# A change to a kernel

A Trainium2 kernel in Tile for eight cores. Each change is traced through the code before it is run; then its result is given, and at the end why.

## The inputs

From the reference program:

~~~python
kernel_name = 'mk_xattn_ffn_d1_seqx_r4_3297f5'
~~~

The reference program's inputs, by name, type and shape, before any split over the cores:

~~~text
x: bfloat16 [32, 256, 256]
ctx_1024: bfloat16 [32, 77, 256]
L0_xattn_Wq: bfloat16 [256, 256]
L0_xattn_bq: bfloat16 [256]
L0_xattn_Wk: bfloat16 [256, 256]
L0_xattn_bk: bfloat16 [256]
L0_xattn_Wv: bfloat16 [256, 256]
L0_xattn_bv: bfloat16 [256]
L0_xattn_Wo: bfloat16 [256, 256]
L0_xattn_bo: bfloat16 [256]
L0_ffn_w1_w: bfloat16 [1024, 256]
L0_ffn_w1_s: bfloat16 [1024]
L0_ffn_w2_w: bfloat16 [1024, 256]
L0_ffn_w2_s: bfloat16 [1024]
L0_ffn_h1_w: bfloat16 [1024, 1024]
L0_ffn_h1_s: bfloat16 [1024]
L0_ffn_h2_w: bfloat16 [1024, 1024]
L0_ffn_h2_s: bfloat16 [1024]
L0_ffn_w3_w: bfloat16 [256, 1024]
L0_ffn_w3_s: bfloat16 [256]
~~~

## The kernel

This version passes the check below.

~~~python
from concourse import mybir
import concourse.bass as bass
AF = mybir.ActivationFunctionType
ALU = mybir.AluOpType
BF = mybir.dt.bfloat16
F32 = mybir.dt.float32
I32 = mybir.dt.int32
AX = mybir.AxisListType
ALL = ("core_a", "core_b", "hbm")
P = 128
NB = 4
TK = 77
H = 8
NEG = -1.0e30
EPS = 1e-5
SCALE = 32.0 ** -0.5
def input_shard_spec():
    return {
        "x": (ALL, None, None),
        "ctx_1024": (ALL, None, None),
        "L0_ffn_w1_w": (ALL, None),
        "L0_ffn_w1_s": (ALL,),
        "L0_ffn_w2_w": (ALL, None),
        "L0_ffn_w2_s": (ALL,),
        "L0_ffn_h1_w": (ALL, None),
        "L0_ffn_h1_s": (ALL,),
        "L0_ffn_h2_w": (ALL, None),
        "L0_ffn_h2_s": (ALL,),
        "L0_ffn_w3_w": (None, ALL),
    }
def _merge(main, side, ratio):
    acc = 0.0
    for _ in main:
        acc += ratio
        while acc >= 1.0 and side is not None:
            acc -= 1.0
            if next(side, "end") == "end":
                side = None
    if side is not None:
        for _ in side:
            pass
def _chain(*gs):
    for g in gs:
        yield from g
def _zip(*gs):
    gs = list(gs)
    while gs:
        for g in list(gs):
            if next(g, "end") == "end":
                gs.remove(g)
            else:
                yield
def _run(g, n=None):
    while n is None or n > 0:
        if next(g, "end") == "end":
            return
        if n is not None:
            n -= 1
def kernel(tc, ins, outs):
    nc = tc.nc
    out = outs[0]
    x_in = ins["x"]
    ctx_in = ins["ctx_1024"]
    NT = 2 * NB
    with (
        tc.sbuf_pool(name="const", bufs=1) as cp,
        tc.sbuf_pool(name="work", bufs=2) as wp,
        tc.psum_pool(name="psf", bufs=4) as psf,
        tc.psum_pool(name="pss", bufs=2) as pss,
        tc.psum_pool(name="pst", bufs=2) as pst,
    ):
        ENG = mybir.EngineType
        order = tc.manual_schedule(engines={ENG.PE, ENG.Activation, ENG.DVE, ENG.Pool})
        order.__enter__()
        nc.scalar.preload_act_table_set("natural_log_exp_and_others")
        xs = cp.tile([P, NB, 2, 256], BF, name="xs")
        cx = cp.tile([TK, NB, 256], BF, name="cx")
        wn = {n: cp.tile([P, 2, 256], BF, name="n_" + n) for n in ("Wq", "Wk", "Wv", "Wo")}
        bias = cp.tile([P, 2, 2], BF, name="bias")
        bo = cp.tile([P, 256], BF, name="bo")
        bv = cp.tile([TK, 256], BF, name="bv")
        sc = cp.tile([P, 6], BF, name="sc")
        wnat = cp.tile([P, 2560], BF, name="wnat")
        w3nat = cp.tile([P, 2, P], BF, name="w3nat")
        offs = {"w1": (0, 256), "w2": (256, 256), "h1": (512, 1024), "h2": (1536, 1024)}
        ident = cp.tile([P, P], BF, name="ident")
        nc.vector.memset(ident[:], 1.0)
        nc.gpsimd.affine_select(out=ident[:], in_=ident[:], pattern=[[-1, P]], compare_op=ALU.is_equal,
                                fill=0.0, base=0, channel_multiplier=1)
        def ldw(e, n):
            e.dma_start(out=wn[n][:], in_=ins["L0_xattn_" + n].rearrange("(t p) d -> p t d", p=P))
        def ldf(e, n):
            o, w = offs[n]
            e.dma_start(out=wnat[:, o:o + w], in_=ins[f"L0_ffn_{n}_w"][:])
        def lds(e, n):
            i = list(offs).index(n)
            e.dma_start(out=sc[:, i:i + 1], in_=ins[f"L0_ffn_{n}_s"].rearrange("(p o) -> p o", o=1))
        nc.sync.dma_start(out=xs[:, 0], in_=x_in[0].rearrange("(t p) d -> p t d", p=P))
        ldw(nc.scalar, "Wk")
        nc.sync.dma_start(out=cx[:], in_=ctx_in.rearrange("b k d -> k b d"))
        ldw(nc.scalar, "Wq")
        ldf(nc.sync, "w1")
        ldf(nc.sync, "w2")
        lds(nc.sync, "w1")
        lds(nc.sync, "w2")
        ldf(nc.sync, "h1")
        ldw(nc.sync, "Wv")
        ldw(nc.sync, "Wo")
        ldf(nc.sync, "h2")
        nc.sync.dma_start(out=w3nat[:], in_=ins["L0_ffn_w3_w"].rearrange("(t p) i -> p t i", p=P))
        nc.sync.dma_start(out=xs[:, 1:NB], in_=x_in[1:NB].rearrange("b (t p) d -> p b t d", p=P))
        for i, n in enumerate(("bk", "bq")):
            nc.gpsimd.dma_start(out=bias[:, i], in_=ins["L0_xattn_" + n].rearrange("(t p) -> p t", p=P))
        lds(nc.gpsimd, "h1")
        lds(nc.gpsimd, "h2")
        w12a = cp.tile([P, 8, 4, P], BF, name="w12a")
        h1a = cp.tile([P, 8, 8, P], BF, name="h1a")
        h2a = cp.tile([P, 8, 8, P], BF, name="h2a")
        w3a = cp.tile([P, 8, 256], BF, name="w3a")
        oall = cp.tile([P, NT, 8, 256], BF, name="oall")
        groups = [list(range(8))]
        NSEND = 6
        coll_cm = tc.collective(replica_groups=groups, shared_outs=[w12a[:], h1a[:], h2a[:], w3a[:], oall[:]],
                                sems=4 + NSEND)
        coll = coll_cm.__enter__()
        kflat = cp.tile([P, NB, 8 * TK], BF, name="kblk")
        kblk = kflat[:].rearrange("p b (m j k) -> p b m j k", m=2, j=4)
        nc.vector.memset(kflat[:, 0].bitcast(I32), 0)
        mask = cp.tile([P, 4, TK], BF, name="mask")
        nc.vector.memset(mask[:], 0.0)
        vext = cp.tile([TK, NB, H, 33], BF, name="vext")
        nc.vector.memset(vext[:, :, :, 32:33], 1.0)
        epst = cp.tile([P, 1], F32, name="epst")
        nc.vector.memset(epst[:], EPS)
        biasf = cp.tile([P, 2, 2], F32, name="biasf")
        nc.vector.memset(kflat[:, 1:NB].bitcast(I32), 0)
        def ln_rstd(srcs, act):
            return ln_fin(ln_stats(srcs), len(srcs), act)
        def behind(inst, first):
            tc.add_manual_dep(inst.ins, first.ins.name,
                              mybir.DependencyInfo(mybir.DependencyClass.NoSync, mybir.DependencyReason.DATA),
                              reason="engine order")
        def ln_stats(srcs, after=None):
            n = len(srcs)
            st = wp.tile([P, n, 6], F32, name=f"st{n}", bufs=4)
            mv = wp.tile([P, n, 2], F32, name=f"mv{n}", bufs=4)
            for i, s_ in enumerate(srcs):
                bi = nc.vector.bn_stats(out=st[:, i], in_=s_)
                if after is not None:
                    behind(bi, after)
                nc.vector.bn_aggr(out=mv[:, i], in_=st[:, i])
            return mv
        def ln_fin(mv, n, act):
            y = wp.tile([P, n], I32, name=f"y{n}", bufs=4)
            yf = y[:].bitcast(F32)
            a = wp.tile([P, n], F32, name=f"a{n}", bufs=4)[:]
            if act:
                nc.scalar.activation(out=a, in_=mv[:, :, 1], func=AF.Ln, bias=epst[:])
                nc.scalar.activation(out=yf, in_=a, func=AF.Exp, scale=-0.5)
            else:
                e = nc.gpsimd
                v = wp.tile([P, n], F32, name=f"v{n}", bufs=4)[:]
                e.tensor_scalar(out=v, in0=mv[:, :, 1], scalar1=EPS, scalar2=None, op0=ALU.add)
                e.tensor_scalar(out=y[:], in0=v.bitcast(I32), scalar1=-0.5, scalar2=1597463007.0,
                                op0=ALU.mult, op1=ALU.add)
                for _ in range(2):
                    e.tensor_tensor(out=a, in0=yf, in1=yf, op=ALU.mult)
                    e.tensor_tensor(out=a, in0=a, in1=v, op=ALU.mult)
                    e.tensor_scalar(out=a, in0=a, scalar1=-0.5, scalar2=1.5, op0=ALU.mult, op1=ALU.add)
                    e.tensor_tensor(out=yf, in0=a, in1=yf, op=ALU.mult)
            return mv, yf
        def ln_apply(dst, src, mvy, i):
            mv, yf = mvy
            return nc.vector.tensor_scalar(out=dst, in0=src, scalar1=mv[:, i, 0:1], scalar2=yf[:, i:i + 1],
                                    op0=ALU.subtract, op1=ALU.mult)
        def evac(e, dst, src):
            if e is nc.scalar:
                nc.scalar.copy(out=dst, in_=src)
            else:
                return nc.vector.tensor_copy(out=dst, in_=src)
        def transp2(dst, src, eng):
            ps = pst.tile([P, 2, P], BF, name="pT", tag="t")
            for k in range(2):
                nc.tensor.transpose(ps[:, k], src[:, k * P:(k + 1) * P], ident[:])
            return evac(eng, dst, ps[:])
        wT = {n: cp.tile([P, 2, 256], BF, name="t_" + n) for n in wn}
        wt_ps = {}
        def wtrans(n, ev=True):
            ps = psf.tile([P, 2, 256], BF, name="pWT", tag="f")
            for t in range(2):
                for k in range(2):
                    nc.tensor.transpose(ps[:, k, t * P:(t + 1) * P], wn[n][:, t, k * P:(k + 1) * P], ident[:])
            wt_ps[n] = ps
            if ev:
                wt_evac(n)
        def wt_evac(n):
            nc.scalar.copy(out=wT[n][:], in_=wt_ps[n][:])
        cT = cp.tile([P, 2, NB, TK], BF, name="cT")
        def ctx_T(b0, n, eng):
            pc = psf.tile([P, 2, NB, 80], BF, name="pc", tag="f")
            for i in range(n):
                for k in range(2):
                    nc.tensor.transpose(pc[:, k, i, 0:TK], cx[:, b0 + i, k * P:(k + 1) * P], ident[0:TK, 0:TK])
            evac(eng, cT[:, :, b0:b0 + n], pc[:, :, 0:n, 0:TK])
        def kproj(b0, n, m, eng):
            pk = psf.tile([P, NB, TK], F32, name="pk", tag="f")
            for k in range(2):
                nc.tensor.matmul(pk[:, 0:n], wT["Wk"][:, k, m * P:(m + 1) * P], cT[:, k, b0:b0 + n],
                                 start=k == 0, stop=k == 1)
            for j in range(4):
                r = slice(32 * j, 32 * j + 32)
                if eng is nc.scalar:
                    nc.scalar.activation(out=kblk[r, b0:b0 + n, m, j, :], in_=pk[r, 0:n], func=AF.Identity,
                                         bias=biasf[r, 0, m:m + 1])
                else:
                    nc.vector.tensor_scalar(out=kblk[r, b0:b0 + n, m, j, :], in0=pk[r, 0:n],
                                            scalar1=biasf[r, 0, m:m + 1], scalar2=None, op0=ALU.add)
        def vproj(b):
            pv = psf.tile([TK, 256], F32, name="pv", tag="f")
            for k in range(2):
                nc.tensor.matmul(pv[:], cT[:, k, b], wT["Wv"][:, k], start=k == 0, stop=k == 1)
            nc.vector.tensor_tensor(
                out=vext[:, b, :, 0:32], in0=pv[:].rearrange("p (h d) -> p h d", d=32),
                in1=bv[:].rearrange("p (h d) -> p h d", d=32), op=ALU.add)
        xb = cp.tile([P, NT, 256], F32, name="xb")
        x1s, xT1s = {}, {}
        def resid(e, ts, after=None):
            for t in ts:
                i = e.tensor_tensor(out=xb[:, t], in0=xs[:, t // 2, t % 2], in1=bo[:], op=ALU.add)
                if after is not None:
                    behind(i, after)
        def s_xhat(st, t, mvy, i):
            st["xh"] = wp.tile([P, 256], BF, name="xh", bufs=3)
            ln_apply(st["xh"][:], xs[:, t // 2, t % 2], mvy, i)
        def s_xT(st, t):
            st["xT"] = wp.tile([P, 2, P], BF, name="xT", bufs=3)
            transp2(st["xT"][:], st["xh"], nc.vector)
        def s_q(st, t):
            pq = pst.tile([P, 2, P], F32, name="pq", tag="t")
            for m in range(2):
                for k in range(2):
                    nc.tensor.matmul(pq[:, m], wT["Wq"][:, k, m * P:(m + 1) * P], st["xT"][:, k],
                                     start=k == 0, stop=k == 1)
            st["qT"] = wp.tile([P, 2, P], BF, name="qT", bufs=3)
            nc.vector.tensor_tensor(out=st["qT"][:], in0=pq[:],
                                    in1=biasf[:, 1].unsqueeze(2).to_broadcast([P, 2, P]), op=ALU.add)
        def s_S(st, t, m):
            b = t // 2
            if m == 0:
                st["Sm"] = wp.tile([P, H, TK], BF, name="Sm", bufs=3)
                st["Pm"] = wp.tile([P, H, TK], BF, name="Pm", bufs=3)
            S = pss.tile([P, 4, TK], F32, name="S")
            hs = slice(4 * m, 4 * m + 4)
            pe_mask = t == 0
            if pe_mask:
                nc.tensor.matmul(S[:], ident[:], mask[:], start=True, stop=False)
            nc.tensor.matmul(S[:], st["qT"][:, m], kflat[:, b, 4 * TK * m:4 * TK * (m + 1)], start=not pe_mask, stop=True)
            if t % 2 == 0 and not pe_mask:
                nc.vector.tensor_tensor(out=S[:], in0=S[:], in1=mask[:], op=ALU.add)
            st["S", m] = S
        def s_mx(st, m):
            st["mx", m] = wp.tile([P, 4, 1], F32, name="mx", bufs=4)
            nc.vector.tensor_reduce(out=st["mx", m][:, :, 0], in_=st["S", m][:], axis=AX.X, op=ALU.max)
        def s_sub(st, m):
            nc.vector.tensor_tensor(out=st["Sm"][:, 4 * m:4 * m + 4], in0=st["S", m][:],
                                    in1=st["mx", m][:].to_broadcast([P, 4, TK]), op=ALU.subtract)
        def s_exp(st, h0, h1):
            nc.scalar.activation(out=st["Pm"][:, h0:h1], in_=st["Sm"][:, h0:h1], func=AF.Exp, scale=SCALE)
        def s_PT(st, t, m, eng=None):
            if m == 0:
                st["PT"] = wp.tile([TK, H, P], BF, name="PT", bufs=3)
            hs = slice(4 * m, 4 * m + 4)
            pP = pst.tile([TK, 4, P], BF, name="pP", tag="t")
            for h in range(4):
                nc.tensor.transpose(pP[:, h], st["Pm"][:, 4 * m + h], ident[:])
            evac(eng or (nc.vector if m else nc.scalar), st["PT"][:, hs], pP[:])
        def s_PV(st, t):
            s_PV1(st, t)
            s_PV2(st)
        def s_PV1(st, t):
            pO = pst.tile([P, H, 33], F32, name="pO", tag="t")
            for h in range(H):
                nc.tensor.matmul(pO[:, h], st["PT"][:, h], vext[:, t // 2, h], start=True, stop=True)
            st["pO"] = pO
        def s_PV2(st):
            pO = st["pO"]
            rz = wp.tile([P, H, 1], F32, name="rz", bufs=3)
            nc.vector.reciprocal(out=rz[:], in_=pO[:, :, 32:33])
            st["O"] = wp.tile([P, H, 32], BF, name="O", bufs=3)
            nc.vector.tensor_tensor(out=st["O"][:], in0=pO[:, :, 0:32], in1=rz[:].to_broadcast([P, H, 32]), op=ALU.mult)
        def s_OT(st, t):
            st["OT"] = wp.tile([P, 2, P], BF, name="OT", bufs=3)
            transp2(st["OT"][:], st["O"][:].rearrange("p h d -> p (h d)"), nc.scalar)
        def s_Wo(st, t):
            py = pst.tile([P, 256], F32, name="py", tag="t")
            for k in range(2):
                nc.tensor.matmul(py[:], st["OT"][:, k], wT["Wo"][:, k], start=k == 0, stop=k == 1)
            st["py"] = py
        def s_x1(st, t):
            x1s[t] = wp.tile([P, 256], F32, name="x1", bufs=6)
            nc.vector.tensor_tensor(out=x1s[t][:], in0=st["py"][:], in1=xb[:, t], op=ALU.add)
        def s_x1hat(st, t, mvy, i):
            st["xh1"] = wp.tile([P, 256], BF, name="xh1", bufs=3)
            return ln_apply(st["xh1"][:], x1s[t][:], mvy, i)
        def ln_in(ts):
            return ln_fin(ln_stats([xs[:, t // 2, t % 2] for t in ts]), len(ts), False)
        sts = [{} for _ in range(NT)]
        def pre_ln(ts):
            mvy = ln_in(ts)
            yield
            yield
            yield
            for i, t in enumerate(ts):
                s_xhat(sts[t], t, mvy, i)
                yield
        def pre_q(ts):
            for f in (s_xT, s_q):
                for t in ts:
                    f(sts[t], t)
                    yield
        def att2(ts, dsts, fill):
            both = [(sts[t], t) for t in ts]
            for m in range(2):
                for st, t in both:
                    s_S(st, t, m)
                    s_mx(st, m)
                    s_sub(st, m)
                    yield
            yield
            for st, t in both:
                s_exp(st, 0, H)
            yield
            for m in range(2):
                for st, t in both:
                    s_PT(st, t, m)
                    yield
            for f in (s_PV, s_OT):
                for st, t in both:
                    f(st, t)
                    yield
            for st, t in both:
                s_Wo(st, t)
                s_x1(st, t)
                yield
            mvy2 = ln_rstd([x1s[t][:] for t in ts], False)
            yield
            yield from fill
            for i, (st, t) in enumerate(both):
                s_x1hat(st, t, mvy2, i)
            yield
            for (st, t), d in zip(both, dsts):
                transp2(d, st["xh1"], nc.vector)
                yield
        cur = {}
        def f_in(ts, n_fill=0):
            N = len(ts) * P
            G = 512 // N
            xT1 = xT1s[ts]
            hT = wp.tile([P, 8, N], BF, name="hT", tag="hg", bufs=6)
            cur[ts] = hT
            for mp in range(8 // G):
                p1 = psf.tile([P, G, N], F32, name="p1", tag="f")
                p2 = psf.tile([P, G, N], F32, name="p2", tag="f")
                for pp, w0 in ((p1, 0), (p2, 2)):
                    for i in range(G):
                        for k in range(2):
                            nc.tensor.matmul(pp[:, i], w12a[:, G * mp + i, w0 + k], xT1[:, k], start=k == 0, stop=k == 1)
                    if w0 == 0:
                        th = wp.tile([P, G, N], BF, name="th", tag="th", bufs=3)
                        nc.scalar.activation(out=th[:], in_=p1[:], func=AF.Tanh, scale=0.5)
                        yield
                u = wp.tile([P, G, N], F32, name="u", tag="u", bufs=3)
                nc.vector.scalar_tensor_tensor(out=u[:], in0=th[:], scalar=1.0, in1=p1[:], op0=ALU.add, op1=ALU.mult)
                nc.vector.tensor_tensor(out=hT[:, G * mp:G * mp + G], in0=u[:], in1=p2[:], op=ALU.mult)
                yield
            if n_fill > 0:
                yield
        def f_hid(ts, wa):
            N = len(ts) * P
            G = 512 // N
            src = cur[ts]
            g = wp.tile([P, 8, N], BF, name="g", tag="hg", bufs=6)
            for mp in range(8 // G):
                p1 = psf.tile([P, G, N], F32, name="p1", tag="f")
                for i in range(G):
                    for k in range(8):
                        nc.tensor.matmul(p1[:, i], wa[:, G * mp + i, k], src[:, k], start=k == 0, stop=k == 7)
                        if (i * 8 + k + 1) * N % 1024 == 0 and (i, k) != (G - 1, 7):
                            yield
                nc.scalar.activation(out=g[:, G * mp:G * mp + G], in_=p1[:], func=AF.Gelu)
                yield
            cur[ts] = g
        sem_i = [4]
        ov = out.rearrange("(r q) t d -> r q t d", r=8).rearrange("r q (t p) d -> (q t) p r d", p=P)
        def f_out(ts):
            n = len(ts)
            ob = wp.tile([P, n, 256], BF, name=f"ob{n}")
            p3 = psf.tile([P, 2, 256], F32, name="p3", tag="f")
            src = cur[ts]
            for i, t in enumerate(ts):
                for k in range(8):
                    nc.tensor.matmul(p3[:, i], src[:, k, i * P:(i + 1) * P], w3a[:, k], start=k == 0, stop=k == 7)
                nc.vector.tensor_tensor(out=ob[:, i], in0=p3[:, i], in1=x1s[t][:], op=ALU.add)
                yield
            recv = coll.sems[sem_i[0]]
            sem_i[0] += 1
            dst = oall[:, ts[0]:ts[0] + n]
            inc = coll.remote_dma_broadcast_einops(dst, ob[:], remote_sem=recv, repeat="R p t f -> S p t R f")
            coll.wait_inc(recv, inc, acquire=[dst])
            for t in ts:
                nc.sync.dma_start(out=ov[t], in_=oall[:, t])
        diag = cp.tile([P, 6, P], BF, name="diag")
        mine = []
        def mk_diag(e, i, n, f=None):
            e.tensor_tensor(out=diag[:, i:i + n], in0=ident[:].unsqueeze(1).to_broadcast([P, n, P]),
                            in1=sc[:, i:i + n].unsqueeze(2).to_broadcast([P, n, P]), op=ALU.mult)
        def shard_T(i, o, nblk, mt, m0, eng):
            ps = psf.tile([P, nblk, P], F32, name="pw", tag="f")
            for k in range(nblk):
                s_ = wnat[:, o + k * P:o + (k + 1) * P] if i < 4 else w3nat[:, k]
                d_ = i + k if i == 4 else (i + k // 2 if i == 0 else i)
                nc.tensor.matmul(ps[:, k], s_, diag[:, d_], start=True, stop=True)
            if eng is None:
                nc.scalar.copy(out=mt[:, 0:2], in_=ps[:, 0:2])
                nc.scalar.mul(out=mt[:, 2:4], in_=ps[:, 2:4], mul=0.5)
            else:
                evac(eng, mt[:, m0:m0 + nblk], ps[:])
        mt12 = cp.tile([P, 4, P], BF, name="mine12")
        mth1 = cp.tile([P, 8, P], BF, name="mineh1")
        mth2 = cp.tile([P, 8, P], BF, name="mineh2")
        mt3 = cp.tile([P, 2, P], BF, name="mine3")
        def send(pi, dst, mt):
            if pi < 3:
                inc = coll.remote_dma_broadcast_einops(dst[:], mt[:], remote_sem=coll.sems[pi], repeat="R p k f -> S p R k f")
            else:
                inc = coll.remote_dma_broadcast_einops(dst[:], mt[:].rearrange("p k f -> p (k f)"),
                                                       remote_sem=coll.sems[pi], repeat="R p f -> S p R f")
            mine.append((pi, inc, dst))
        def xT1_for(ts):
            tl = wp.tile([P, 2, len(ts) * P], BF, name=f"xT1_{len(ts)}", bufs=4)
            xT1s[ts] = tl
            return [tl[:, :, i * P:(i + 1) * P] for i in range(len(ts))]
        (d1,) = xT1_for((1,))
        (d0,) = xT1_for((0,))
        A, B = {}, {}
        mvA = ln_stats([xs[:, 0, 1]])
        mvB = ln_stats([xs[:, 0, 0]])
        wtrans("Wk", False)
        ctx_T(0, 1, nc.vector)
        yA = ln_fin(mvA, 1, True)
        yB = ln_fin(mvB, 1, True)
        wt_evac("Wk")
        s_xhat(A, 1, yA, 0)
        s_xhat(B, 0, yB, 0)
        nc.vector.tensor_copy(out=biasf[:, 0], in_=bias[:, 0])
        wtrans("Wq")
        s_xT(A, 1)
        mk_diag(nc.gpsimd, 0, 2)
        mk_diag(nc.gpsimd, 2, 1)
        kproj(0, 1, 0, nc.vector)
        kproj(0, 1, 1, nc.scalar)
        nc.vector.tensor_copy(out=biasf[:, 1], in_=bias[:, 1])
        nc.gpsimd.affine_select(out=mask[:], in_=mask[:], pattern=[[0, 4], [-1, TK]], compare_op=ALU.is_ge,
                                fill=NEG, base=0, channel_multiplier=1)
        nc.gpsimd.dma_start(out=bv[:], in_=ins["L0_xattn_bv"][:].partition_broadcast(TK))
        s_q(A, 1)
        s_xT(B, 0)
        shard_T(0, 0, 4, mt12, 0, None)
        send(0, w12a, mt12)
        nc.gpsimd.dma_start(out=bo[:], in_=ins["L0_xattn_bo"][:].partition_broadcast(P))
        nc.gpsimd.dma_start(out=sc[:, 4:6], in_=ins["L0_ffn_w3_s"].rearrange("(t p) -> p t", p=P))
        mk_diag(nc.gpsimd, 3, 1)
        resid(nc.gpsimd, (1, 0))
        s_S(A, 1, 0)
        s_S(A, 1, 1)
        s_mx(A, 0)
        s_mx(A, 1)
        s_sub(A, 0)
        s_sub(A, 1)
        wtrans("Wv")
        s_exp(A, 0, 4)
        s_exp(A, 4, 8)
        s_q(B, 0)
        vproj(0)
        s_PT(A, 1, 0)
        s_PT(A, 1, 1)
        mv23 = ln_stats([xs[:, 1, 0], xs[:, 1, 1]])
        wtrans("Wo")
        shard_T(2, 512, 4, mth1, 0, nc.scalar)
        s_PV(A, 1)
        shard_T(2, 1024, 4, mth1, 4, nc.scalar)
        send(1, h1a, mth1)
        mk_diag(nc.gpsimd, 4, 2)
        s_S(B, 0, 0)
        s_OT(A, 1)
        y23 = ln_fin(mv23, 2, True)
        s_xhat(sts[2], 2, y23, 0)
        s_mx(B, 0)
        s_S(B, 0, 1)
        s_sub(B, 0)
        s_Wo(A, 1)
        s_x1(A, 1)
        mvA = ln_stats([x1s[1][:]])
        s_mx(B, 1)
        s_exp(B, 0, 4)
        yA = ln_fin(mvA, 1, True)
        s_sub(B, 1)
        s_x1hat(A, 1, yA, 0)
        s_xhat(sts[3], 3, y23, 1)
        s_exp(B, 4, 8)
        nc.scalar.preload_act_table_set("gelu_and_others")
        shard_T(3, 1536, 4, mth2, 0, nc.scalar)
        gate = transp2(d1, A["xh1"], nc.vector)
        s_PT(B, 0, 0, nc.vector)
        s_PT(B, 0, 1, nc.vector)
        shard_T(3, 2048, 4, mth2, 4, nc.scalar)
        send(2, h2a, mth2)
        shard_T(4, 0, 2, mt3, 0, nc.scalar)
        send(3, w3a, mt3)
        for pi, inc, dst in mine:
            coll.wait_inc(coll.sems[pi], inc, acquire=[dst[:]])
        resid(nc.gpsimd, range(2, 4))
        f1 = f_in((1,))
        s_PV(B, 0)
        _run(f1, 2)
        s_OT(B, 0)
        _run(f1, 1)
        s_Wo(B, 0)
        _run(f1, 1)
        s_x1(B, 0)
        yB = ln_rstd([x1s[0][:]], False)
        resid(nc.gpsimd, range(4, NT))
        pq = pre_q((2, 3))
        ctx_T(1, 3, nc.scalar)
        _run(pq, 1)
        kproj(1, 3, 0, nc.scalar)
        vproj(1)
        f1 = f_hid((1,), h1a)
        _run(f1, 1)
        _run(pq, 1)
        _run(f1, 1)
        kproj(1, 3, 1, nc.vector)
        _run(f1, 1)
        s_x1hat(B, 0, yB, 0)
        _run(f1, 1)
        _run(pq, 1)
        _run(f1, 2)
        transp2(d0, B["xh1"], nc.vector)
        _run(pq, 1)
        _run(f1)
        def v23():
            vproj(2)
            yield
            vproj(3)
            yield
        d = xT1_for((2, 3))
        _merge(_chain(f_in((0,), 1), f_hid((1,), h2a), f_hid((0,), h1a), f_hid((0,), h2a),
                      f_out((1,)), f_out((0,))), _chain(att2((2, 3), d, v23()), pre_ln((4, 5))), 1.0)
        d = xT1_for((4, 5))
        _merge(_chain(f_in((2, 3), 1), f_hid((2, 3), h1a), f_hid((2, 3), h2a), f_out((2, 3))),
               _chain(pre_q((4, 5)), att2((4, 5), d, pre_ln((6, 7)))), 0.85)
        d = xT1_for((6,)) + xT1_for((7,))
        _merge(_chain(f_in((4, 5), 1), f_hid((4, 5), h1a), f_hid((4, 5), h2a), f_out((4, 5))),
               _chain(pre_q((6, 7)), att2((6, 7), d, iter((0, 0, 0)))), 0.75)
        _run(_chain(f_in((6,)), f_hid((6,), h1a), f_in((7,)), f_hid((6,), h2a), f_hid((7,), h1a), f_out((6,)),
                    f_hid((7,), h2a), f_out((7,))))
        order.__exit__(None, None, None)
        coll_cm.__exit__(None, None, None)
~~~

## The check

Each version is built for the chip and then run in the instruction-level simulator with its race detector on. The run must end, and the outputs must be finite and agree with the reference within bounds. A version can fail by a data race, a semaphore race, a deadlock, NaN or inf, wrong values, a read of memory that it has not written, or a refusal by the build. The simulator fills memory that was never written with NaN and refuses most reads of bytes that still belong to an earlier tile. Tile gives a tile its slot at its first write; tiles of one tag take their slots in the order in which the code first writes them, while other ready work may be reordered; a deadlock over slots is found when the kernel is built.

## Change 1, to the kernel above

~~~diff
--- before.py
+++ after.py
@@ -305,54 +305,8 @@
         def ln_in(ts):
             return ln_fin(ln_stats([xs[:, t // 2, t % 2] for t in ts]), len(ts), False)
         sts = [{} for _ in range(NT)]
-        def pre_ln(ts):
-            mvy = ln_in(ts)
-            yield
-            yield
-            yield
-            for i, t in enumerate(ts):
-                s_xhat(sts[t], t, mvy, i)
-                yield
-        def pre_q(ts):
-            for f in (s_xT, s_q):
-                for t in ts:
-                    f(sts[t], t)
-                    yield
-        def att2(ts, dsts, fill):
-            both = [(sts[t], t) for t in ts]
-            for m in range(2):
-                for st, t in both:
-                    s_S(st, t, m)
-                    s_mx(st, m)
-                    s_sub(st, m)
-                    yield
-            yield
-            for st, t in both:
-                s_exp(st, 0, H)
-            yield
-            for m in range(2):
-                for st, t in both:
-                    s_PT(st, t, m)
-                    yield
-            for f in (s_PV, s_OT):
-                for st, t in both:
-                    f(st, t)
-                    yield
-            for st, t in both:
-                s_Wo(st, t)
-                s_x1(st, t)
-                yield
-            mvy2 = ln_rstd([x1s[t][:] for t in ts], False)
-            yield
-            yield from fill
-            for i, (st, t) in enumerate(both):
-                s_x1hat(st, t, mvy2, i)
-            yield
-            for (st, t), d in zip(both, dsts):
-                transp2(d, st["xh1"], nc.vector)
-                yield
         cur = {}
-        def f_in(ts, n_fill=0):
+        def f_in(ts, by_tanh=False):
             N = len(ts) * P
             G = 512 // N
             xT1 = xT1s[ts]
@@ -361,19 +315,26 @@
             for mp in range(8 // G):
                 p1 = psf.tile([P, G, N], F32, name="p1", tag="f")
                 p2 = psf.tile([P, G, N], F32, name="p2", tag="f")
+                th = wp.tile([P, G, N], BF, name="th", tag="th", bufs=3)
+                cuts = [(0, G)] if mp < 8 // G - 1 else [(0, G // 2), (G // 2, G)]
                 for pp, w0 in ((p1, 0), (p2, 2)):
                     for i in range(G):
                         for k in range(2):
                             nc.tensor.matmul(pp[:, i], w12a[:, G * mp + i, w0 + k], xT1[:, k], start=k == 0, stop=k == 1)
                     if w0 == 0:
-                        th = wp.tile([P, G, N], BF, name="th", tag="th", bufs=3)
-                        nc.scalar.activation(out=th[:], in_=p1[:], func=AF.Tanh, scale=0.5)
+                        for c0, c1 in cuts:
+                            nc.scalar.activation(out=th[:, c0:c1], in_=p1[:, c0:c1], func=AF.Tanh if by_tanh else AF.Silu,
+                                                 scale=0.5 if by_tanh else 1.0)
                         yield
-                u = wp.tile([P, G, N], F32, name="u", tag="u", bufs=3)
-                nc.vector.scalar_tensor_tensor(out=u[:], in0=th[:], scalar=1.0, in1=p1[:], op0=ALU.add, op1=ALU.mult)
-                nc.vector.tensor_tensor(out=hT[:, G * mp:G * mp + G], in0=u[:], in1=p2[:], op=ALU.mult)
-                yield
-            if n_fill > 0:
+                if by_tanh:
+                    u = wp.tile([P, G, N], F32, name="u", tag="u", bufs=2)
+                    nc.vector.scalar_tensor_tensor(out=u[:], in0=th[:], scalar=1.0, in1=p1[:], op0=ALU.add, op1=ALU.mult)
+                    nc.vector.scalar_tensor_tensor(out=hT[:, G * mp:G * mp + G], in0=u[:], scalar=0.5, in1=p2[:],
+                                                   op0=ALU.mult, op1=ALU.mult)
+                else:
+                    for c0, c1 in cuts:
+                        nc.vector.tensor_tensor(out=hT[:, G * mp + c0:G * mp + c1], in0=th[:, c0:c1], in1=p2[:, c0:c1],
+                                                op=ALU.mult)
                 yield
         def f_hid(ts, wa):
             N = len(ts) * P
@@ -420,11 +381,7 @@
                 s_ = wnat[:, o + k * P:o + (k + 1) * P] if i < 4 else w3nat[:, k]
                 d_ = i + k if i == 4 else (i + k // 2 if i == 0 else i)
                 nc.tensor.matmul(ps[:, k], s_, diag[:, d_], start=True, stop=True)
-            if eng is None:
-                nc.scalar.copy(out=mt[:, 0:2], in_=ps[:, 0:2])
-                nc.scalar.mul(out=mt[:, 2:4], in_=ps[:, 2:4], mul=0.5)
-            else:
-                evac(eng, mt[:, m0:m0 + nblk], ps[:])
+            evac(eng, mt[:, m0:m0 + nblk], ps[:])
         mt12 = cp.tile([P, 4, P], BF, name="mine12")
         mth1 = cp.tile([P, 8, P], BF, name="mineh1")
         mth2 = cp.tile([P, 8, P], BF, name="mineh2")
@@ -465,7 +422,7 @@
         nc.gpsimd.dma_start(out=bv[:], in_=ins["L0_xattn_bv"][:].partition_broadcast(TK))
         s_q(A, 1)
         s_xT(B, 0)
-        shard_T(0, 0, 4, mt12, 0, None)
+        shard_T(0, 0, 4, mt12, 0, nc.scalar)
         send(0, w12a, mt12)
         nc.gpsimd.dma_start(out=bo[:], in_=ins["L0_xattn_bo"][:].partition_broadcast(P))
         nc.gpsimd.dma_start(out=sc[:, 4:6], in_=ins["L0_ffn_w3_s"].rearrange("(t p) -> p t", p=P))
@@ -484,7 +441,6 @@
         vproj(0)
         s_PT(A, 1, 0)
         s_PT(A, 1, 1)
-        mv23 = ln_stats([xs[:, 1, 0], xs[:, 1, 1]])
         wtrans("Wo")
         shard_T(2, 512, 4, mth1, 0, nc.scalar)
         s_PV(A, 1)
@@ -493,8 +449,6 @@
         mk_diag(nc.gpsimd, 4, 2)
         s_S(B, 0, 0)
         s_OT(A, 1)
-        y23 = ln_fin(mv23, 2, True)
-        s_xhat(sts[2], 2, y23, 0)
         s_mx(B, 0)
         s_S(B, 0, 1)
         s_sub(B, 0)
@@ -506,63 +460,117 @@
         yA = ln_fin(mvA, 1, True)
         s_sub(B, 1)
         s_x1hat(A, 1, yA, 0)
-        s_xhat(sts[3], 3, y23, 1)
+        mv23 = ln_stats([xs[:, 1, 0], xs[:, 1, 1]])
         s_exp(B, 4, 8)
-        nc.scalar.preload_act_table_set("gelu_and_others")
-        shard_T(3, 1536, 4, mth2, 0, nc.scalar)
-        gate = transp2(d1, A["xh1"], nc.vector)
+        transp2(d1, A["xh1"], nc.vector)
+        y23 = ln_fin(mv23, 2, True)
+        nc.scalar.preload_act_table_set("silu_and_others")
         s_PT(B, 0, 0, nc.vector)
         s_PT(B, 0, 1, nc.vector)
-        shard_T(3, 2048, 4, mth2, 4, nc.scalar)
+        def arrived(n):
+            for pi, inc, dst in mine[:n]:
+                coll.wait_inc(coll.sems[pi], inc, acquire=[dst[:]])
+            del mine[:n]
+        arrived(2)
+        f1 = f_in((1,))
+        _run(f1, 1)
+        shard_T(3, 1536, 4, mth2, 0, nc.scalar)
+        s_PV(B, 0)
+        _run(f1, 1)
+        shard_T(3, 2048, 4, mth2, 4, nc.vector)
         send(2, h2a, mth2)
-        shard_T(4, 0, 2, mt3, 0, nc.scalar)
-        send(3, w3a, mt3)
-        for pi, inc, dst in mine:
-            coll.wait_inc(coll.sems[pi], inc, acquire=[dst[:]])
-        resid(nc.gpsimd, range(2, 4))
-        f1 = f_in((1,))
-        s_PV(B, 0)
-        _run(f1, 2)
         s_OT(B, 0)
         _run(f1, 1)
         s_Wo(B, 0)
+        shard_T(4, 0, 2, mt3, 0, nc.scalar)
+        send(3, w3a, mt3)
         _run(f1, 1)
+        arrived(2)
         s_x1(B, 0)
         yB = ln_rstd([x1s[0][:]], False)
-        resid(nc.gpsimd, range(4, NT))
-        pq = pre_q((2, 3))
+        resid(nc.gpsimd, range(2, NT))
+        for i in range(2):
+            s_xhat(sts[2 + i], 2 + i, y23, i)
         ctx_T(1, 3, nc.scalar)
-        _run(pq, 1)
+        s_xT(sts[2], 2)
         kproj(1, 3, 0, nc.scalar)
+        s_xT(sts[3], 3)
         vproj(1)
         f1 = f_hid((1,), h1a)
-        _run(f1, 1)
-        _run(pq, 1)
-        _run(f1, 1)
+        _run(f1, 2)
         kproj(1, 3, 1, nc.vector)
+        s_q(sts[2], 2)
         _run(f1, 1)
         s_x1hat(B, 0, yB, 0)
         _run(f1, 1)
-        _run(pq, 1)
+        s_q(sts[3], 3)
         _run(f1, 2)
         transp2(d0, B["xh1"], nc.vector)
-        _run(pq, 1)
         _run(f1)
-        def v23():
-            vproj(2)
-            yield
-            vproj(3)
-            yield
+        def place(main, items):
+            items = sorted(items, key=lambda it: it[0])
+            n = 0
+            for _ in main:
+                while items and items[0][0] <= n:
+                    items.pop(0)[1]()
+                n += 1
+            for _, f in items:
+                f()
+        def on(f, *a):
+            return lambda: f(*a)
+        kept = {}
+        def it_ln1(ts, n0, n1):
+            def a():
+                kept[ts] = ln_in(ts)
+            def b():
+                for i, t in enumerate(ts):
+                    s_xhat(sts[t], t, kept[ts], i)
+            return [(n0, a), (n1, b)]
+        def it_q(ts, n):
+            c, d = ts
+            return [(n, on(s_xT, sts[c], c)), (n + 1, on(s_xT, sts[d], d)),
+                    (n + 3, on(s_q, sts[c], c)), (n + 4, on(s_q, sts[d], d))]
+        def it_S(ts, ns):
+            def f(t, m):
+                s_S(sts[t], t, m)
+                s_mx(sts[t], m)
+                s_sub(sts[t], m)
+            return [(n, on(f, t, m)) for n, (m, t) in zip(ns, [(m, t) for m in range(2) for t in ts])]
+        def it_rest(ts, ds, n_exp, n_pt, n_pv, n_ot, n_wo, n_hat):
+            a, b = ts
+            def ex():
+                for t in ts:
+                    s_exp(sts[t], 0, H)
+            def wo(t):
+                s_Wo(sts[t], t)
+                s_x1(sts[t], t)
+            def nrm():
+                kept[ts, 1] = ln_rstd([x1s[t][:] for t in ts], False)
+            def hat():
+                for i, t in enumerate(ts):
+                    s_x1hat(sts[t], t, kept[ts, 1], i)
+            r = [(n_exp, ex)]
+            r += [(n_pt + i, on(s_PT, sts[t], t, m)) for i, (m, t) in enumerate([(m, t) for m in range(2) for t in ts])]
+            for n, f in ((n_pv, s_PV), (n_ot, s_OT)):
+                r += [(n, on(f, sts[a], a)), (n + 1, on(f, sts[b], b))]
+            r += [(n_wo, on(wo, a)), (n_wo + 1, on(wo, b)), (n_wo + 2, nrm), (n_hat, hat)]
+            r += [(n_hat + 1 + i, on(transp_x1, ds[i], sts[t])) for i, t in enumerate(ts)]
+            return r
+        def transp_x1(dst, st):
+            return transp2(dst, st["xh1"], nc.vector)
         d = xT1_for((2, 3))
-        _merge(_chain(f_in((0,), 1), f_hid((1,), h2a), f_hid((0,), h1a), f_hid((0,), h2a),
-                      f_out((1,)), f_out((0,))), _chain(att2((2, 3), d, v23()), pre_ln((4, 5))), 1.0)
+        place(_chain(f_in((0,), True), f_hid((1,), h2a), f_hid((0,), h1a), f_hid((0,), h2a), f_out((1,)), f_out((0,))),
+              it_S((2, 3), (1, 2, 4, 6)) + it_rest((2, 3), d, 8, 12, 17, 19, 21, 27)
+              + it_ln1((4, 5), 10, 18) + [(14, on(vproj, 2)), (16, on(vproj, 3))] + it_q((4, 5), 22)
+              + it_S((4, 5), (28, 29, 29, 29))[:2])
         d = xT1_for((4, 5))
-        _merge(_chain(f_in((2, 3), 1), f_hid((2, 3), h1a), f_hid((2, 3), h2a), f_out((2, 3))),
-               _chain(pre_q((4, 5)), att2((4, 5), d, pre_ln((6, 7)))), 0.85)
+        place(_chain(f_in((2, 3)), f_hid((2, 3), h1a), f_hid((2, 3), h2a), f_out((2, 3))),
+              it_S((4, 5), (0, 0, 1, 3))[2:] + it_rest((4, 5), d, 7, 11, 17, 20, 23, 30)
+              + it_ln1((6, 7), 14, 21) + it_q((6, 7), 26) + it_S((6, 7), (34, 36, 38, 40)))
         d = xT1_for((6,)) + xT1_for((7,))
-        _merge(_chain(f_in((4, 5), 1), f_hid((4, 5), h1a), f_hid((4, 5), h2a), f_out((4, 5))),
-               _chain(pre_q((6, 7)), att2((6, 7), d, iter((0, 0, 0)))), 0.75)
-        _run(_chain(f_in((6,)), f_hid((6,), h1a), f_in((7,)), f_hid((6,), h2a), f_hid((7,), h1a), f_out((6,)),
+        place(_chain(f_in((4, 5)), f_hid((4, 5), h1a), f_hid((4, 5), h2a), f_out((4, 5))),
+              it_rest((6, 7), d, 7, 11, 17, 20, 23, 30))
+        _run(_chain(f_in((6,)), f_in((7,)), f_hid((6,), h1a), f_hid((6,), h2a), f_hid((7,), h1a), f_out((6,)),
                     f_hid((7,), h2a), f_out((7,))))
         order.__exit__(None, None, None)
         coll_cm.__exit__(None, None, None)
~~~

### Trace

1. Hunks in order.
 a. `pre_ln`, `pre_q`, `att2` go; `f_in` gets `by_tanh`; `th` is made before the matmuls; `cuts`; Silu path; `u` bufs 3 to 2; the `n_fill` yield goes.
 b. `shard_T` loses its `eng is None` branch, which scaled the w2 half of `mt12` by 0.5; the call for shard 0 passes `nc.scalar`.
 c. `mv23`, `y23` and `s_xhat` for tiles 2, 3 move later.
 d. The preload names `silu_and_others`; `arrived(2)` waits for sems 0 and 1 before sends 2 and 3; `shard_T(3)` and `shard_T(4)` interleave with `f_in((1,))`, one of them evacuated on DVE.
 e. `resid` merges to `range(2, NT)`; the Q path of 2, 3 is written out.
 f. `place` and the `it_*` lists replace `_merge`; the final chain reorders `f_in((7,))`.

2. Scale of the gated product. Earlier: `(tanh(a/2)+1)*a*(b/2)`, with b/2 coming from the halved weights. That is silu(a)*b. Now `evac(eng, mt[:, m0:m0 + nblk], ps[:])` leaves w2 whole, nblk 4, m0 0, all four blocks written. Silu path: `th = silu(p1)`, `hT = th*p2`, no half needed. Tanh path: `u=(th+1)*p1`, then `scalar=0.5` with mult and mult by p2. Both give silu(a)*b, so removing the 0.5 is matched in both branches.

3. Are the cuts complete? N=128 gives G=4, two trips: mp=0 has (0,4), mp=1 has (0,2),(2,4). N=256 gives G=2, four trips: mp=3 has (0,1),(1,2). All of `th` and `hT[:, G*mp:G*mp+G]` is written. In the tanh branch the full `th[:]` read follows both halves. Operands: `tensor_tensor` takes `th` from SBUF and `p2` from PSUM; the second `scalar_tensor_tensor` takes `u` from SBUF and `p2` from PSUM. Each has one PSUM tensor input, which the Trainium skill's page "PSUM — Partial Sum Buffer" permits. `p1` and `p2` are separate tiles in separate banks, so the next matmuls do not share a bank with the ACT read.

4. Does the early wait make a cross-core cycle? Sends 0 and 1 are written before `arrived(2)` on every core, and their inputs (`shard_T(0)`, both `shard_T(2)`) use nothing remote. So sems 0 and 1 are reached everywhere. Sends 2 and 3 depend on work behind that wait, but no core's wait on sems 0 or 1 needs them. The second `arrived(2)` follows both sends. `del mine[:n]` drops the first two entries, so the second call takes pi 2 and 3, each once. First readers: `w12a` in `f_in((1,))` after the first call; `h1a` in `f_hid((1,), h1a)` after it; `h2a` and `w3a` first read inside the first `place`, after the second call. No cycle and no unacquired read.

5. PSUM slots in that stretch, tag `f`, 4 slots. First writes: p1(mp0), ps of shard 3, p2(mp0), ps of shard 3 second half, p1(mp1), p2(mp1), then shard 4. Although `p2` is created before the yield, its slot comes at its first write. The fifth takes p1(mp0)'s slot, freed by the Silu read; the sixth takes the first ps, freed by the ACT copy written before. Every release precedes in program order. Tag `t`: `pO`, `pT`, `py`; `py` of B lives until `s_x1(B, 0)`, with only `f` tiles between. No deadlock. Four `_run` calls (1+1+1+1) meet exactly the four yields of `f_in((1,))`, so all of `hT` is written before the new `f_hid((1,), h1a)`.

6. Prologue for tiles 2 and 3. `y23` exists before both `s_xhat` calls. `sts[2]["xh"]` precedes `s_xT(sts[2], 2)`, and each `s_q` follows its `s_xT`. `xh` has 3 slots: 1, 0, 2, then 3 reuses tile 1's, released at `s_xT(A, 1)`. `y23` uses Ln and Exp ahead of the preload. `kproj(1,3,0)`, `kproj(1,3,1)` and `vproj(1)` are all there. `gate` has no reader.

7. First `place`: yields 4+8+8+8+1+1 = 30, n=0..29. S for 2, 3 at 1, 2, 4, 6; exp 8; PT 12..15; PV 17, 18; OT 19, 20; Wo 21, 22; norm 23; hat 27; transposes 28, 29. For 4, 5: stats 10, xhat 18, xT 22, 23, q 25, 26, S m=0 at 28, 29. `vproj(2)` at 14, `vproj(3)` at 16. Is anything used before its writer? exp at 8 follows S at 6; q at 25 follows xT at 22; S at 28 follows q at 25. The `[:2]` slice takes (m0,t4),(m0,t5). Items left over would run after the loop.

8. Second `place`: `f_in((2,3))` gives 8 yields, each `f_hid` 16, `f_out` 2: 42. `[2:]` gives m=1 for t=4 at 1 and t=5 at 3, completing S before exp at 7. PV of 4 at 17 has `vext` of b=2. For 6, 7: stats 14, xhat 21, xT 26, 27, q 29, 30, S 34..40. Transposes 31, 32 fill `xT1s[(4,5)]` before the third chain. Third: exp 7 to transposes 31, 32, before the last chain. Names `kept[ts]` and `kept[ts, 1]` are different keys.

9. SBUF slots with the longer overlaps. `Sm` (3): 1, 0, 2, 3, 4, 5; Sm5 at 29 takes Sm2's, released by exp at 8; Sm7 at 36 takes Sm4's, released at 7. `qT`: qT5 at 26 takes qT2's, last read at 4; qT7 at 30 takes qT4's, last read at 1. `xh1`: tile 3 takes A's, read by the `d1` transpose. `mv2`, `y2` with 4 slots never have more than about three alive. `x1` (6): tile 6 takes tile 1's, after `f_out((1,))`.

10. Tag `hg` (6): hT1, g1, hT0, g1', g0, g0', hT23 and on. hT23 takes hT1's, read by h1a long before. At the end hT6 and hT7 are alive together, then g6, g6', g7, g7': the seventh-back tile is always consumed. `f_in((7,))` needs `xT1s[(7,)]`, filled in the third `place`. SBUF shrinks by one `u` slot.

11. Does ACT run with the right tables? Silu, Tanh, Gelu and Exp interleave after the preload. "ScalarE: Activation LUTs" in the Trainium skill lists Silu as a function and says a back-end pass puts loads before activations that need one. The exact name `silu_and_others` is not in that page's table; its table ends without claiming to be full. This stays a small unknown.

12. Output semaphores: six `f_out` calls, (1), (0), (2,3), (4,5), (6), (7), take sems 4..9 of 4+6. Unique, in range.

13. Weighing. The riskiest new access is PE's read of `w12a` while sends 2 and 3 are still unissued; `arrived(2)` after sends 0 and 1 closes it. The 0.5 is balanced in both branches, the placed items follow their producers, and slots free in program order. The only residue is the table-set name. The forecast is that it passes.

Verdict before the run: it passes the check (chance of passing: 88 in 100).

### Result

The version passed the check.

## Why change 1 passed

A near version failed with a data race:

~~~text
concourse.bass_interp.WorkerRaceCondition: Worker process crashed during simulation: 1 (exit code 1), 3 (exit code 1), 5 (exit code 1), 7 (exit code 1), 8 (exit code 1)
Worker 1 raised bass_rust.RaceCondition: Multi-core race on w12a_145: prior op issued by core 0, current op issued by core 0 (detected on core 0)
READ(w12a_145) without proper synchronization with prior op WRITE(w12a_145) that updates collective_0_88 to 8, but this READ only waited on collective_0_88 >= 0.
[cut]
~~~

From that version to this one:

~~~diff
--- before.py
+++ after.py
@@ -468,4 +468,9 @@
         s_PT(B, 0, 0, nc.vector)
         s_PT(B, 0, 1, nc.vector)
+        def arrived(n):
+            for pi, inc, dst in mine[:n]:
+                coll.wait_inc(coll.sems[pi], inc, acquire=[dst[:]])
+            del mine[:n]
+        arrived(2)
         f1 = f_in((1,))
         _run(f1, 1)
@@ -481,6 +486,5 @@
         send(3, w3a, mt3)
         _run(f1, 1)
-        for pi, inc, dst in mine:
-            coll.wait_inc(coll.sems[pi], inc, acquire=[dst[:]])
+        arrived(2)
         s_x1(B, 0)
         yB = ln_rstd([x1s[0][:]], False)
~~~

The weakest place is PE's first read of `w12a`, the matmul in `f_in((1,))` on `w12a[:, G * mp + i, w0 + k]`. Eight senders' pushes fill that buffer. By the settled tool facts, `coll.wait_inc` as called here executes nothing: it declares the count, and of the accesses of the `acquire=` buffer only later ones wait for it.

So its place in the text decides. Here `arrived(2)` stands before `f1 = f_in((1,))` and takes the entries for `w12a` and `h1a`. The second call takes `h2a` and `w3a` before their first reads.

In the near version the loop `for pi, inc, dst in mine:` came only after the last `_run(f1, 1)`, so all of `f_in((1,))` had already read `w12a`. The message says that: the READ "only waited on collective_0_88 >= 0" while a WRITE updates it to 8. The pair is likely that matmul and a push of `send(0, w12a, mt12)`. The original kernel declared all four waits before `f_in((1,))`.

The early call makes no cycle: sends 0 and 1 use local shards only and are written before it, so the counts they feed never need sends 2 or 3. The move of the 0.5 is also balanced: both branches of `f_in` give silu(a)*b.

The trace in hindsight. The forecast was right, and step 4 decided it by placing the first `arrived(2)` ahead of the `w12a` reads and finding no cycle.

Step 5 is false: "p1(mp1), p2(mp1), then shard 4". `shard_T(4, ...)` is written before the last `_run(f1, 1)`, so the order is p1(mp1), shard 4, p2(mp1). Shard 4 is the sixth first write and takes the first shard 3 slot; p2(mp1) is seventh and takes p2(mp0)'s. Those holders are read earlier, so no deadlock follows.

Step 10 is false: "seventh-back tile". With six `hg` slots hT23, the seventh tile, takes hT1's, which is the sixth-back.

The pass settles step 11's doubt whether the build accepts `silu_and_others`; the chip is not run.

To carry over. When sends or readers of a collective's shared buffer are reordered, check that each `wait_inc` naming that buffer in `acquire=` is written before its first read, and that the sends feeding that count do not depend on that read.
